# Conditioned transformer block: attention, gated feed-forward, quantized second feed-forward, generated adapter

A Trainium2 kernel in raw Bass, and a series of changes to it. Each change is traced through the code, then its result is given.

The kernel runs in consecutive blocks over 2048 tokens: statistics and projections first, attention over quads of heads next, then a pipelined last block over four chunks of 512 tokens. In the last block ACT, DVE and PE each act on their own kinds of step from one common list, built by `schedule()` from 64 G and U matmul slots with smaller steps placed `behind` them. Only semaphore counts, many of them computed from positions in that list by `nth`, order the engines against each other. PSUM banks 0 to 3 form two pairs for G and U, banks 4 and 5 accumulate O, and banks 6 and 7 are shared in turn by the steps in `misc`. Normalized activations are kept as a high and a low float32r half, `n_hi` and `n_lo`, in a two-slot ring indexed by `norm_n`.

## The inputs

The reference program's inputs, by name, type and shape:

~~~text
x: float32 [2, 1024, 256]
cond_256: float32 [2, 64]
L0_cond_attn_gamma_w: float32 [256, 64]
L0_cond_attn_beta_w: float32 [256, 64]
L0_cond_W_q: float32 [256, 256]
L0_cond_W_k: float32 [256, 256]
L0_cond_W_v: float32 [256, 256]
L0_cond_W_o: float32 [256, 256]
L0_cond_attn_alpha_w: float32 [256, 64]
L0_cond_ffn_gamma_w: float32 [256, 64]
L0_cond_ffn_beta_w: float32 [256, 64]
L0_cond_gate_w: float32 [1024, 256]
L0_cond_hidden_w: float32 [1024, 256]
L0_cond_out_w: float32 [256, 1024]
L0_cond_out_b: float32 [256]
L0_cond_ffn_alpha_w: float32 [256, 64]
L1_cond_weight: float32 [256]
L1_cond_bias: float32 [256]
L1_cond_lin_w: float32 [256, 64]
L1_cond_lin_b: float32 [256]
L2_cond_norm_w: float32 [256, 64]
L2_cond_up_w: float32 [2048, 256]
L2_cond_down_w: float32 [256, 1024]
L3_cond_Wd: float32 [128, 256]
L3_cond_bd: float32 [128]
L3_cond_Wu: float32 [256, 128]
L3_cond_bu: float32 [256]
L3_cond_Wdd: float32 [32768, 64]
L3_cond_bdd: float32 [32768]
L3_cond_Wdu: float32 [32768, 64]
L3_cond_bdu: float32 [32768]
~~~

## The kernel

This version passes the check below. Parts that the changes do not touch are left out, as marked.

~~~python
from contextlib import ExitStack
import concourse.bass as bass
from concourse import mybir
F32 = mybir.dt.float32
F32R = mybir.dt.float32r
BF16 = mybir.dt.bfloat16
ALU = mybir.AluOpType
ACT = mybir.ActivationFunctionType
AX = mybir.AxisListType
B, S, D = 2, 1024, 256
T = B * S
P = 128
KD = D // P
CH = 512
NCH = T // CH
HEADS, HD = 16, 16
JH = 4
NQ = HEADS // JH
QUADS = B * NQ
NCOND = 64
HID = 1024
NJ = HID // P
BN = 128
KT = S // P
ROWS = 6 * HD
MROWS = ROWS + 3
SCALE = (HEADS / D) ** 0.5
STEPS = 2 * KT
MAXTILES = JH * KT * 2
RING = 3
UCOLS = (2 * KD * HID + NJ * D) // QUADS
HGROUPS = 16
GW = 4 * CH
MAGIC = 12582912.0
AG, AB, AA, FG, FB, FA, NRM, LIN = range(8)
V_OUTB, V_W, V_B, V_LINB, V_BU, V_BD = range(6)
Q_PARTS, K_PARTS = (0, 1, 2, 0, 1, 0), (0, 0, 0, 1, 1, 2)
NORM = ("N1", "N2", "N3", "W W1", "W2", "W3", "S S1", "S2", "S3", "S4", "S5")
NORM_AT = (0, 0, 1, 2, 2, 3, 4, 4, 5, 5, 6)
LAYER = ("E2", "M M1", "M2", "M3", "V V1", "V2", "V3", "V4", "V5", "R R1", "R2", "R3", "R4", "R5")
LAYER_AT = (-1, 0, 0, 0, 1, 2, 2, 3, 3, 4, 4, 5, 5, 6)
ADAPTER = ("X1", "X2", "L L1 L2", "Y Y1")
ADAPTER_AT = (1, 1, 2, 3)
ORDER = (("G", 0), ("G", 1), ("G", 2), ("U", 0), ("G", 3), ("U", 1), ("U", 2), ("U", 3))
def schedule():
    tiles = CH // P
    first = {part: NJ * n for n, part in enumerate(ORDER)}
    slots = [(kind, c, *((j,) if kind == "G" else (j // 2, j % 2)))
             for kind, c in ORDER for j in range(NJ)]
    behind = [[] for _ in range(len(slots) + NJ)]
    def chain(c, begin, kinds, places):
        for group, at in zip(kinds, places):
            behind[min(begin + at, len(behind) - 1)] += [(kind, c) for kind in group.split()]
    for c in range(NCH):
        for t in range(tiles):
            s = first["U", c] + 2 * t + 1
            behind[s].append(("Q", c, t))
            for kind, lag in (("T", 3), ("D", 4), ("Z", 5)):
                behind[s + lag].append((kind, c, t))
    for c in range(NCH):
        for j in range(NJ):
            s = first["G", c] + j
            behind[s + 1].append(("H", c, j))
            behind[s + 2].append(("O", c, j))
        behind[s + 2] += [("E", c), ("E1", c)]
    for c in range(1, NCH):
        chain(c, first["G", c] - NJ, NORM, NORM_AT)
    for c in range(NCH):
        chain(c, first["U", c] - NJ, LAYER, LAYER_AT)
    for c in range(NCH):
        chain(c, first["U", c] + 2 * tiles + 4, ADAPTER, ADAPTER_AT)
    out = [(kind, 0) for kind in " ".join(NORM).split()]
    for n, steps in enumerate(behind):
        if n < len(slots):
            out.append(slots[n])
        out += steps
    return out
def build(nc, x_in, cond_in, condw_in, vecs_in, w1_in, wo_in, ffn_in, up_in, down_in,
          hyp_in, wd_in, bdd_in, wu_in, bdu_in, ident_in, out):
    ctx = ExitStack()
    with ctx:
        origin = -(-nc.sbuf_base // 32) * 32
        cursor = [origin]
        def place(name, shape, dtype):
            size = 2 if dtype == BF16 else 4
            for n in shape[1:]:
                size *= n
            at = cursor[0]
            cursor[0] += -(-size // 32) * 32
            assert cursor[0] <= nc.sbuf_usable_end, (name, cursor[0])
            return nc.alloc_sbuf_tensor_at(name, list(shape), dtype, offset=at)
        def sem(name):
            return ctx.enter_context(nc.semaphore(name))
        x_t = place("x_t", [P, KD, T], F32)
        mean_w = place("mean_w", [P, P], F32)
        ident32 = place("ident32", [P, P], F32)
        ident16 = place("ident16", [P, P], BF16)
        vecs = place("vecs", [P, 6, KD], F32)
        cv = place("cv", [P, 8, KD, B], F32)
        tar = place("tar", [P, KD, B], F32)
        ln_scale = place("ln_scale", [P, KD], F32)
        ln_bias = place("ln_bias", [P, KD, B], F32)
        norm_s = place("norm_s", [P, KD, B], F32)
        fa_bias = place("fa_bias", [P, KD, B], F32)
        eps = place("eps", [P, 2], F32)
        wmean = place("wmean", [P, 4], F32)
        wo_hi = place("wo_hi", [P, KD, D], F32R)
        wo_lo = place("wo_lo", [P, KD, D], F32R)
        tern = place("tern", [P, NJ, D], BF16)
        wd_hi = place("wd_hi", [P, B, KD, BN], F32R)
        wd_lo = place("wd_lo", [P, B, KD, BN], F32R)
        wu_hi = place("wu_hi", [P, B, D], F32R)
        wu_lo = place("wu_lo", [P, B, D], F32R)
        ffn_at = cursor[0]
# ... lines 115 to 123 left out
        cursor[0] = phase_at
        v_all = place("v_all", [P, QUADS, KT, JH * HD], F32)
        block_at = cursor[0]
        w1_raw = place("w1_raw", [P, KD, 3 * D], F32)
        wo_raw = place("wo_raw", [P, KD, D], F32)
        condw = place("condw", [NCOND, 8 * D], F32)
        cond = place("cond", [NCOND, B], F32)
        down_raw = place("down_raw", [P, NJ, D], F32)
        down_q = place("down_q", [P, NJ, D], F32)
        sq1 = place("sq1", [P, 2, KD, CH], F32)
        sqs1 = place("sqs1", [P, 2, CH], F32)
# ... lines 135 to 140 left out
        cursor[0] = block_at
        q_st = place("q_st", [P, RING, JH * S], BF16)
        k_st = place("k_st", [P, RING, JH * S], BF16)
        probs = place("probs", [P, 2, JH, CH], F32)
        av_sb = place("av_sb", [P, 2, CH], F32)
        v_aug = place("v_aug", [P, KT, JH, 2 * HD], F32)
        hyp_w = place("hyp_w", [P, 2, GW], F32)
        hyp_sb = place("hyp_sb", [P, 2, CH], F32)
        hyp_c = place("hyp_c", [P, 32], F32)
        unit_raw = place("unit_raw", [P, UCOLS], F32)
        tile_max = place("tile_max", [P, MAXTILES], F32)
        neg_max = place("neg_max", [P, P], F32)
        max_parts = place("max_parts", [32, 3, P], BF16)
        max_rem = place("max_rem", [32, P], F32)
        hd = place("hd", [P, B, KD, BN], F32)
        hu = place("hu", [P, B, D], F32)
        wd_raw = place("wd_raw", [P, KD, BN], F32)
        bdd_raw = place("bdd_raw", [P, KD, BN], F32)
        wu_raw = place("wu_raw", [P, D], F32)
        bdu_raw = place("bdu_raw", [P, D], F32)
# ... lines 161 to 164 left out
        o4_lo = place("o4_lo", [P, KD, CH], F32R)
        up_raw = place("up_raw", [P, 2, CH], F32)
        y_sb = up_raw
        up_hi = place("up_hi", [P, KD, 2 * HID], F32R)
        up_lo = place("up_lo", [P, KD, 2 * HID], F32R)
        sq = place("sq", [P, KD, CH], F32)
        sqs = place("sqs", [P, CH], F32)
        std = place("std", [P, CH], F32)
        xn = place("xn", [P, KD, CH], F32)
        n_hi = place("n_hi", [P, 2, KD, CH], F32R)
        n_lo = place("n_lo", [P, 2, KD, CH], F32R)
        act_sb = place("act_sb", [P, 2, CH], F32)
        gf = place("gf", [P, 2, CH], F32)
        g_hi = place("g_hi", [P, 3, CH], F32R)
        g_lo = place("g_lo", [P, 3, CH], F32R)
        ht = place("ht", [P, 2, HID], F32)
        amax = place("amax", [P, 4, 4], F32)
        qb = place("qb", [P, 2, HID], BF16)
        qt = place("qt", [P, NJ, P], BF16)
        ytok = place("ytok", [P, 2, D], F32)
        dnf = place("dnf", [P, CH], F32)
        dn_hi = place("dn_hi", [P, CH], F32R)
        dn_lo = place("dn_lo", [P, CH], F32R)
        osb = place("osb", [P, 2, CH], F32)
        ps = ctx.enter_context(nc.psum_tensor("ps", [P, 8, CH], F32))
        d_qk = nc.dram_tensor("d_qk", (2, 3, QUADS, JH * HD, S), BF16).ap()
        d_o = nc.dram_tensor("d_o", (QUADS, JH * HD, S), F32).ap()
        d_l = nc.dram_tensor("d_l", (QUADS, JH * HD, S), F32).ap()
        d_hyp = nc.dram_tensor("d_hyp", (2 * B, HGROUPS * GW), F32).ap()
        def cs(c):
            return slice(c * CH, (c + 1) * CH)
        def three(pe, dst, pairs, start=True, stop=True):
            n = len(pairs)
            for i, (w_hi, w_lo, x_hi, x_lo) in enumerate(pairs):
                nc.tensor.matmul(dst, w_hi, x_hi, start=start and i == 0, stop=False)
                nc.tensor.matmul(dst, w_lo, x_hi, start=False, stop=False)
                last = nc.tensor.matmul(dst, w_hi, x_lo, start=False, stop=stop and i == n - 1)
            return last
        x_loaded = [sem(f"x_loaded{c}") for c in range(NCH)]
        cond_loaded, w1_loaded, down_loaded = sem("cond_loaded"), sem("w1_loaded"), sem("down_loaded")
# ... lines 205 to 218 left out
        with nc.Block() as block:
# ... lines 220 to 244 left out
            def _(pool):
                nc.gpsimd.memset(mean_w[:], 1.0 / D).then_inc(const_set, 1)
                nc.gpsimd.memset(eps[:, 0:1], 1e-6).then_inc(const_set, 1)
                nc.gpsimd.memset(eps[:, 1:2], 1e-5).then_inc(const_set, 1)
                pool.wait_ge(w_hi_done, 1)
                nc.gpsimd.tensor_tensor(w1_lo[:], w1_raw[:], w1_hi[:].bitcast(F32),
# ... lines 251 to 268 left out
            def _(act):
                def square(c):
                    act.wait_ge(x_loaded[c], 16)
                    if c >= 2:
                        act.wait_ge(sqs1_done, c - 1)
                    nc.scalar.activation(sq1[:, c % 2], x_t[:, :, cs(c)],
                                         ACT.Square).then_inc(sq1_done, 1)
# ... lines 276 to 282 left out
                for c in range(NCH):
# ... lines 284 to 286 left out
                    nc.scalar.activation(std1[:, c % 2], ps[:, c, :], ACT.Sqrt,
                                         bias=eps[:, 0:1]).then_inc(std1_done, 1)
                    act.wait_ge(xn1_done, c + 1)
                    for k in range(KD):
# ... lines 291 to 296 left out
                def mid(c, m):
                    act.wait_ge(rem_done, 4 * c + m + 1)
                    nc.scalar.copy(parts[:, c % 2, m, 1, :], rem[:, m, :]).then_inc(qk_mid, 1)
# ... lines 300 to 313 left out
            def _(dve):
                def sum_squares(c):
                    dve.wait_ge(sq1_done, c + 1)
                    if c >= 2:
                        dve.wait_ge(stat1_ready, c - 1)
                    nc.vector.tensor_tensor(sqs1[:, c % 2], sq1[:, c % 2, 0], sq1[:, c % 2, 1],
                                            ALU.add).then_inc(sqs1_done, 1)
# ... lines 321 to 326 left out
                for c in range(NCH):
                    b = c // 2
                    dve.wait_ge(std1_done, c + 1)
                    nc.vector.reciprocal(rstd1[:, c % 2], std1[:, c % 2]).then_inc(rstd1_done, 1)
                    dve.wait_ge(rstd1_done, c + 1)
                    if c >= 2:
# ... lines 333 to 346 left out
                def ternary():
# ... lines 348 to 354 left out
                    dve.wait_ge(tern_step, 1)
                    nc.vector.reciprocal(wmean[:, 2:3], wmean[:, 1:2]).then_inc(tern_step, 1)
                    dve.wait_ge(tern_step, 2)
                    nc.vector.tensor_scalar(down_q[:], down_raw[:], wmean[:, 2:3], MAGIC,
# ... lines 359 to 459 left out
        CLOSE = STEPS - 4
        AHEAD = MAXTILES - CLOSE * 4
        GEN = (2, 9)
        ST_BANK, AV_BANK, HYP_BANK, MAX_BANK = 0, 4, 5, 6
        STACK_INC = 16 * 2 * len(Q_PARTS)
        def stack(buf, slot, rows, at, width):
            if isinstance(slot, int):
                return buf[0:rows, slot, at:at + width]
            flat = buf[0:rows].rearrange("p r c -> p (r c)")
            return flat[:, bass.ds(slot * (JH * S) + at, width)]
        with nc.Block() as block:
# ... lines 471 to 485 left out
                def load_neg(quad, slot):
                    for g in range(3):
                        flat = q_st[ROWS + g:ROWS + g + 1].rearrange("p r c -> p (r c)")
                        dst = (flat[:, slot * JH * S:(slot + 1) * JH * S] if isinstance(slot, int)
                               else flat[:, bass.ds(slot * (JH * S), JH * S)])
                        sp.dma_start(dst.rearrange("o (r q) -> o r q", q=P),
                                     max_parts[:, g, :]).then_inc(neg_loaded, 16)
                def load_group(group, gi):
                    src = (hyp_in[:, group * GW:(group + 1) * GW] if isinstance(group, int)
                           else hyp_in[:, bass.ds(group * GW, GW)])
                    sp.dma_start(hyp_w[:, gi], src).then_inc(hyp_loaded[gi], 16)
                def store_group(i, gi):
                    sp.wait_ge(hyp_out, 2 * i + gi + 2)
                    for j in range(4):
                        col = (2 * i + gi) * GW + j * CH
                        dst = (d_hyp[:, col:col + CH] if isinstance(i, int)
                               else d_hyp[:, bass.ds(col, CH)])
                        sp.dma_start(dst, hyp_sb[32 * j:32 * j + 2 * B, gi, :]).then_inc(
                            hyp_stored[gi], 16)
                def load_unit(i):
                    src = (ffn_in[:, i * UCOLS:(i + 1) * UCOLS] if isinstance(i, int)
                           else ffn_in[:, bass.ds(i * UCOLS, UCOLS)])
                    sp.dma_start(unit_raw[:], src).then_inc(unit_loaded, 16)
                def store_av(i, c):
                    sp.wait_ge(av_out, 2 * i + c + 2)
                    for j in range(JH):
                        for dram, row in ((d_o, 32 * j), (d_l, 32 * j + HD)):
                            if isinstance(i, int):
                                dst = dram[i, HD * j:HD * (j + 1), cs(c)]
                            else:
                                dst = dram[bass.ds(i, 1), HD * j:HD * (j + 1), cs(c)].rearrange(
                                    "i p t -> (i p) t")
                            sp.dma_start(dst, av_sb[row:row + HD, c, :]).then_inc(
                                av_stored[c], 16)
# ... lines 520 to 603 left out
                def exponentials(i, s):
                    g = i * STEPS + s
                    act.wait_ge(av_done, g + 1)
                    for pair in range(2):
                        act.wait_ge(st_ready, 2 * g + pair + 1)
                        nc.scalar.activation(probs[:, s % 2, 2 * pair:2 * pair + 2, :],
                                             ps[:, ST_BANK + 2 * pair:ST_BANK + 2 * pair + 2, :],
                                             ACT.Exp, scale=SCALE).then_inc(exp_done, 1)
                def sums_out(i, c):
                    act.wait_ge(av_done, i * STEPS + (KT * (c + 1) + 2))
                    act.wait_ge(av_stored[c], i * 128 + 16)
                    nc.scalar.copy(av_sb[:, c, :], ps[:, AV_BANK, :]).then_inc(av_out, 1)
                def generated_out(i, gi):
                    act.wait_ge(hyp_ready, 2 * i + gi + 1)
                    act.wait_ge(hyp_stored[gi], i * 64 + 16)
                    nc.scalar.copy(hyp_sb[:, gi, :], ps[:, HYP_BANK, :]).then_inc(hyp_out, 1)
                def quad_exps(i, last):
                    for s in range(STEPS):
                        if s + 1 < STEPS:
                            exponentials(i, s + 1)
                        elif not last:
                            exponentials(i + 1, 0)
                        if s % KT == KT - 1:
                            sums_out(i, s // KT)
                        if s - 2 in GEN:
                            generated_out(i, s // KT)
# ... lines 630 to 637 left out
            def _(dve):
                def maxima(quad, n0, n1):
                    for n in range(n0, n1):
                        dve.wait_ge(max_ready, quad * MAXTILES + n + 1)
                        nc.vector.reduce_max(tile_max[:, n:n + 1], ps[:, MAX_BANK + n % 2, :],
                                             AX.X).then_inc(max_done, 1)
# ... lines 644 to 693 left out
                for gen, _, _, hi, _ in jobs:
                    nc.vector.tensor_copy(hi, gen).then_inc(gen_step, 1)
                dve.wait_ge(gen_step, 12)
                for gen, _, _, hi, lo in jobs:
# ... lines 698 to 700 left out
            def _(pe):
                def max_tile(quad, slot, n):
                    j, qt_, half = n // (2 * KT), n // 2 % KT, n % 2
                    if not isinstance(quad, int) or quad * MAXTILES + n >= 2:
                        pe.wait_ge(max_done, quad * MAXTILES + (n - 1))
                    nc.tensor.matmul(ps[:, MAX_BANK + n % 2, :],
                                     stack(q_st, slot, ROWS, j * S + qt_ * P, P),
                                     stack(k_st, slot, ROWS, j * S + half * CH, CH),
                                     start=True, stop=True).then_inc(max_ready, 1)
                def transpose_maxima(quad):
                    pe.wait_ge(neg_ready, quad + 1)
                    if not isinstance(quad, int) or quad > 0:
                        pe.wait_ge(hyp_out, 2 * quad + 1)
                    nc.tensor.transpose(ps[:, HYP_BANK, 0:P], neg_max[:],
                                        ident32[:]).then_inc(neg_t_ready, 1)
                def scores(i, slot, s, pair):
                    c, kt = s // KT, s % KT
                    pe.wait_ge(exp_done, (i * STEPS + s) * 2 + (pair + 1))
                    for j in (2 * pair, 2 * pair + 1):
                        last = nc.tensor.matmul(
                            ps[:, ST_BANK + j, :],
                            stack(k_st, slot, MROWS, j * S + kt * P, P),
                            stack(q_st, slot, MROWS, j * S + c * CH, CH),
                            start=True, stop=True)
                    last.then_inc(st_ready, 1)
                def values(i, s, half):
# ... lines 727 to 733 left out
                    if half == 0:
                        if s in (0, 2):
                            pe.wait_ge(v_staged, 2 * i + (1 if s == 0 else 2))
                        if kt == 0:
                            pe.wait_ge(av_out, 2 * i + (c + 1))
# ... lines 739 to 745 left out
                def generate(i, gi):
                    pe.wait_ge(hyp_loaded[gi], 16 * i + 16)
                    pe.wait_ge(hyp_out, 2 * i + (gi + 1))
                    if gi == 0:
                        pe.wait_ge(neg_split, 4 * i + 4)
                    for j in range(4):
                        last = nc.tensor.matmul(ps[32 * j:32 * j + 32, HYP_BANK, :], hyp_c[:],
                                                hyp_w[:, gi, j * CH:(j + 1) * CH],
                                                start=True, stop=True)
                    last.then_inc(hyp_ready, 1)
# ... lines 756 to 806 left out
        hf_done, n_hi_done, n_lo_done = sem("hf_done"), sem("n_hi_done"), sem("n_lo_done")
        g_ready, silu_done, gf_done = sem("g_ready"), sem("silu_done"), sem("gf_done")
        g_hi_done, g_lo_done, out_ready = sem("g_hi_done"), sem("g_lo_done"), sem("out_ready")
        y_out, x2_done, xc_done = sem("y_out"), sem("x2_done"), sem("xc_done")
        x3_done = sem("x3_done")
        u_ready, gelu_done, ht_done = sem("u_ready"), sem("gelu_done"), sem("ht_done")
        q_step, qb_done, t_ready = sem("q_step"), sem("qb_done"), sem("t_ready")
        qt_done, d_ready, y_done = sem("qt_done"), sem("d_ready"), sem("y_done")
# ... lines 815 to 820 left out
        def nth(kinds):
            return {st: n for n, st in enumerate(s for s in steps if s[0] in kinds)}
        stat_n = nth(("S", "M", "V", "R"))
        root_n = nth(("S", "V", "R"))
        norm_n = nth(("S", "R"))
        pair_n = nth(("G", "U"))
        o4_n = nth(("N2", "X1"))
        def tile_no(c, t):
            return (CH // P) * c + t
        def pair_free(st):
            if st[0] == "G":
                return gf_done, NJ * st[1] + st[2] + 1
            return ht_done, 2 * tile_no(st[1], st[2]) + st[3] + 1
        pair_steps = list(pair_n)
        misc = []
        for st in steps:
            kind, c = st[0], st[1]
            tn = tile_no(c, st[2]) if kind in ("T", "D", "Z") else 0
            for f in range(KD if kind in ("W", "Y") else 1):
                root = root_n.get(st, 0) + 1
                free = {
                    "W": (x1_done, 2 * c + f + 1), "M": (xc_done, c + 1),
                    "S": (std_done, root), "V": (std_done, root), "R": (std_done, root),
                    "T": (qt_done, tn + 1), "D": (y_done, tn + 1), "Z": (x4_done, tn + 1),
                    "L": (dnf_done, c + 1), "Y": (osb_done, 2 * c + f + 1),
                }.get(kind)
                if free:
                    misc.append((st, f, free))
        misc_at = {(st, f): n for n, (st, f, _) in enumerate(misc)}
        def misc_bank(st, f=0):
            return 6 + misc_at[st, f] % 2
        def norm_read(n):
            kind, c = list(norm_n)[n]
            return (g_ready, NJ * (c + 1)) if kind == "S" else (u_ready, 2 * tile_no(c + 1, 0))
        def o4_read(n):
            kind, c = list(o4_n)[n]
            return (w_ready, 2 * c + 2) if kind == "N2" else (l1_ready, c + 1)
        def sq_read(n):
            st = list(root_n)[n]
            return (n_lo_done, 2 * norm_n[st] + 2) if st in norm_n else (sqs_done, stat_n[st] + 1)
        with nc.Block() as block:
            @block.sync
            def _(sp):
                def load_chunk(c):
                    if c:
                        sp.wait_ge(o4_lo_done, o4_n["N2", c - 1] + 1)
                    b, half = c // 2, c % 2
                    for k in range(KD):
                        for dst, dram in ((o_c, d_o), (l_c, d_l)):
                            rows = dram[b * NQ + 2 * k:b * NQ + 2 * k + 2, :, cs(half)]
                            sp.dma_start(dst[:, k, :], rows.rearrange("i r t -> (i r) t")).then_inc(
                                ol_loaded, 16)
# ... lines 873 to 894 left out
            def _(pool):
                for u in range(8):
                    k, q = u // 4, u % 4
                    pool.wait_ge(up_loaded[u % 2], 16 * (u // 2 + 1))
                    nc.gpsimd.tensor_copy(up_hi[:, k, q * CH:(q + 1) * CH],
                                          up_raw[:, u % 2]).then_inc(up_hi_done, 1)
                    pool.wait_ge(up_hi_done, u + 1)
                    nc.gpsimd.tensor_tensor(up_lo[:, k, q * CH:(q + 1) * CH], up_raw[:, u % 2],
                                            up_hi[:, k, q * CH:(q + 1) * CH].bitcast(F32),
                                            ALU.subtract).then_inc(up_lo_done, 1)
            @block.scalar
            def _(act):
                def square(st_next):
                    n = root_n[st_next]
                    if n:
                        act.wait_ge(*sq_read(n - 1))
                    nc.scalar.activation(sq[:], x_t[:, :, cs(st_next[1])],
                                         ACT.Square).then_inc(sq_done, 1)
                def free_act_sb(st):
                    u = pair_n[st]
                    if u >= 2:
                        act.wait_ge(*pair_free(pair_steps[u - 2]))
                    return act_sb[:, u % 2], ps[:, 2 * (u % 2) + (st[0] == "U"), :]
                for st in steps:
                    kind, c = st[0], st[1]
                    b = c // 2
                    if kind in ("N2", "X1"):
# ... lines 922 to 924 left out
                        if kind == "N2":
                            act.wait_ge(onorm_done, c + 1)
                            nc.scalar.copy(o4_hi[:], o_c[:]).then_inc(o4_hi_done, 1)
                        else:
                            act.wait_ge(x4_done, 4 * c + 4)
                            nc.scalar.copy(o4_hi[:], x_t[:, :, cs(c)]).then_inc(o4_hi_done, 1)
# ... lines 931 to 933 left out
                    elif kind == "M2":
                        act.wait_ge(xc_done, c + 1)
                        square(("V", c))
                    elif kind == "V4":
                        act.wait_ge(x3_done, 2 * c + 2)
                        square(("R", c))
                    elif kind in ("S1", "V1", "R1"):
                        stat = (kind[0], c)
                        act.wait_ge(stat_ready, stat_n[stat] + 1)
                        if root_n[stat]:
                            act.wait_ge(scaled_done, root_n[stat])
                        e = 1 if kind == "V1" else 0
                        nc.scalar.activation(std[:], ps[:, misc_bank(stat), :], ACT.Sqrt,
                                             bias=eps[:, e:e + 1]).then_inc(std_done, 1)
                    elif kind in ("S4", "R4"):
                        act.wait_ge(scaled_done, root_n[kind[0], c] + 1)
                        n = norm_n[kind[0], c]
                        if n >= 2:
                            act.wait_ge(*norm_read(n - 2))
                        for k in range(KD):
                            if kind == "S4":
                                nc.scalar.activation(
                                    n_hi[:, n % 2, k], xn[:, k], ACT.Identity,
                                    bias=cv[:, FB, k, b:b + 1],
                                    scale=cv[:, FG, k, b:b + 1]).then_inc(n_hi_done, 1)
                            else:
                                nc.scalar.activation(
                                    n_hi[:, n % 2, k], xn[:, k], ACT.Identity,
                                    scale=norm_s[:, k, b:b + 1]).then_inc(n_hi_done, 1)
                    elif kind == "G":
                        n = NJ * c + st[2]
                        dst, src = free_act_sb(st)
                        act.wait_ge(g_ready, n + 1)
                        nc.scalar.activation(dst, src, ACT.Silu).then_inc(silu_done, 1)
                    elif kind == "H":
                        n = NJ * c + st[2]
                        act.wait_ge(gf_done, n + 1)
                        if n >= 3:
                            act.wait_ge(out_ready, n - 2)
                        nc.scalar.copy(g_hi[:, n % 3], gf[:, n % 2]).then_inc(g_hi_done, 1)
                    elif kind == "E":
                        act.wait_ge(out_ready, NJ * c + NJ)
                        if c:
                            act.wait_ge(x2_done, 2 * c)
                        else:
                            act.wait_ge(up_lo_done, 8)
                        for f in range(KD):
                            nc.scalar.activation(y_sb[:, f], ps[:, 4 + f, :], ACT.Identity,
                                                 bias=fa_bias[:, f, b:b + 1],
                                                 scale=cv[:, FA, f, b:b + 1]).then_inc(y_out, 1)
                    elif kind == "U":
                        n = 2 * tile_no(c, st[2]) + st[3]
                        dst, src = free_act_sb(st)
                        act.wait_ge(u_ready, n + 1)
                        nc.scalar.activation(dst, src, ACT.Gelu).then_inc(gelu_done, 1)
                    elif kind == "T":
                        n = tile_no(c, st[2])
                        act.wait_ge(t_ready, n + 1)
                        if n:
# ... lines 993 to 995 left out
                    elif kind == "D":
                        n = tile_no(c, st[2])
                        act.wait_ge(d_ready, n + 1)
                        if n >= 2:
                            act.wait_ge(z_ready, n - 1)
                        nc.scalar.activation(ytok[:, n % 2], ps[:, misc_bank(st), 0:D],
                                             ACT.Identity,
                                             scale=amax[:, n % 4, 3:4]).then_inc(y_done, 1)
                    elif kind == "L1":
# ... lines 1005 to 1009 left out
            @block.vector
            def _(dve):
                def sum_squares(st_next):
                    dve.wait_ge(sq_done, root_n[st_next] + 1)
                    dve.wait_ge(stat_ready, stat_n[st_next]) if stat_n[st_next] else None
                    nc.vector.tensor_tensor(sqs[:], sq[:, 0], sq[:, 1],
                                            ALU.add).then_inc(sqs_done, 1)
                def scaled(stat, dst):
                    n = root_n[stat]
                    dve.wait_ge(rstd_done, n + 1)
                    nc.vector.tensor_tensor(dst, x_t[:, :, cs(stat[1])],
                                            std[:].unsqueeze(1).broadcast_to([P, KD, CH]),
                                            ALU.mult).then_inc(scaled_done, 1)
                    dve.wait_ge(scaled_done, n + 1)
                for st in steps:
                    kind, c = st[0], st[1]
                    b = c // 2
                    xc = x_t[:, :, cs(c)]
                    if kind == "N1":
                        dve.wait_ge(ol_loaded, 64 * c + 64)
                        nc.vector.reciprocal(l_c[:], l_c[:]).then_inc(linv_done, 1)
                        dve.wait_ge(linv_done, c + 1)
                        nc.vector.tensor_tensor(o_c[:], o_c[:], l_c[:],
# ... lines 1033 to 1043 left out
                        for f in range(KD):
                            dve.wait_ge(w_ready, 2 * c + f + 1)
                            nc.vector.scalar_tensor_tensor(
                                xc[:, f], ps[:, misc_bank(("W", c), f), :], cv[:, AA, f, b:b + 1],
                                xc[:, f], ALU.mult, ALU.add).then_inc(x1_done, 1)
                    elif kind == "W3":
                        sum_squares(("S", c))
                    elif kind == "M3":
                        sum_squares(("V", c))
                    elif kind == "V5":
                        sum_squares(("R", c))
                    elif kind in ("S2", "V2", "R2"):
                        dve.wait_ge(std_done, root_n[kind[0], c] + 1)
                        nc.vector.reciprocal(std[:], std[:]).then_inc(rstd_done, 1)
                    elif kind == "M1":
                        dve.wait_ge(stat_ready, stat_n["M", c] + 1)
                        nc.vector.tensor_tensor(
                            xc, xc,
                            ps[:, misc_bank(("M", c)), :].unsqueeze(1).broadcast_to([P, KD, CH]),
                            ALU.subtract).then_inc(xc_done, 1)
                    elif kind == "V3":
                        scaled(("V", c), xc)
                        for k in range(KD):
                            nc.vector.tensor_scalar(xc[:, k], xc[:, k], ln_scale[:, k:k + 1],
                                                    ln_bias[:, k, b:b + 1], ALU.mult,
                                                    ALU.add).then_inc(x3_done, 1)
                    elif kind in ("S3", "R3"):
                        n = norm_n[kind[0], c]
                        if n:
                            dve.wait_ge(n_hi_done, 2 * n)
                        scaled((kind[0], c), xn[:])
                        for k in range(KD):
                            if kind == "S3":
                                nc.vector.tensor_scalar(sq[:, k], xn[:, k],
                                                        cv[:, FG, k, b:b + 1],
                                                        cv[:, FB, k, b:b + 1], ALU.mult,
                                                        ALU.add).then_inc(hf_done, 1)
                            else:
                                nc.vector.tensor_scalar(sq[:, k], xn[:, k],
                                                        norm_s[:, k, b:b + 1], None,
                                                        ALU.mult).then_inc(hf_done, 1)
                    elif kind in ("S5", "R5"):
                        n = norm_n[kind[0], c]
                        for k in range(KD):
                            dve.wait_ge(hf_done, 2 * n + k + 1)
                            dve.wait_ge(n_hi_done, 2 * n + k + 1)
                            nc.vector.tensor_tensor(n_lo[:, n % 2, k], sq[:, k],
                                                    n_hi[:, n % 2, k].bitcast(F32),
                                                    ALU.subtract).then_inc(n_lo_done, 1)
                    elif kind == "G":
                        n = NJ * c + st[2]
                        dve.wait_ge(silu_done, n + 1)
                        if n >= 2:
                            dve.wait_ge(g_lo_done, n - 1)
                        u = pair_n[st] % 2
                        nc.vector.tensor_tensor(gf[:, n % 2], act_sb[:, u], ps[:, 2 * u + 1, :],
                                                ALU.mult).then_inc(gf_done, 1)
                    elif kind == "H":
                        n = NJ * c + st[2]
                        dve.wait_ge(gf_done, n + 1)
                        dve.wait_ge(g_hi_done, n + 1)
# ... lines 1105 to 1118 left out
                    elif kind == "U":
                        t, jj = st[2], st[3]
                        n = 2 * tile_no(c, t) + jj
                        dve.wait_ge(gelu_done, n + 1)
                        u = pair_n[st] % 2
                        nc.vector.tensor_tensor(ht[:, t % 2, cs(jj)], act_sb[:, u],
                                                ps[:, 2 * u, :], ALU.mult).then_inc(ht_done, 1)
                    elif kind == "Q":
                        t = st[2]
                        n = tile_no(c, t)
                        h, a = ht[:, t % 2, :], amax[:, n % 4]
                        dve.wait_ge(ht_done, 2 * n + 2)
# ... lines 1131 to 1137 left out
                        dve.wait_ge(q_step, 7 * n + 2)
                        nc.vector.reciprocal(a[:, 2:3], a[:, 1:2]).then_inc(q_step, 1)
                        nc.vector.tensor_scalar(a[:, 3:4], a[:, 1:2], wmean[:, 1:2], 1.0 / 127.0,
                                                ALU.mult, ALU.mult).then_inc(q_step, 1)
# ... lines 1142 to 1180 left out
            def _(pe):
                def take_misc(st, f=0):
                    n = misc_at[st, f]
                    if n >= 2:
                        pe.wait_ge(*misc[n - 2][2])
                    return ps[:, misc_bank(st, f), :]
                def take_pair(st):
                    u = pair_n[st]
                    if u >= 2:
                        pe.wait_ge(*pair_free(pair_steps[u - 2]))
                    return ps[:, 2 * (u % 2), :], ps[:, 2 * (u % 2) + 1, :]
                for st in steps:
                    kind, c = st[0], st[1]
# ... lines 1194 to 1204 left out
                        pe.wait_ge(sqs_done, stat_n[st] + 1)
                        nc.tensor.matmul(dst, mean_w[:], sqs[:], start=True,
                                         stop=True).then_inc(stat_ready, 1)
                    elif kind == "G":
                        j = st[2]
                        banks = take_pair(st)
                        if j == 0:
                            pe.wait_ge(n_hi_done, 2 * norm_n["S", c] + 2)
                            pe.wait_ge(n_lo_done, 2 * norm_n["S", c] + 2)
                        n = norm_n["S", c] % 2
                        for which in range(2):
                            pairs = []
                            for k in range(KD):
                                at = k * 2 * HID + which * HID + j * P
                                pairs.append((ffn_hi[:, at:at + P], ffn_lo[:, at:at + P],
                                              n_hi[:, n, k], n_lo[:, n, k]))
                            last = three(pe, banks[which], pairs)
                        last.then_inc(g_ready, 1)
                    elif kind == "O":
                        j = st[2]
                        n = NJ * c + j
                        pe.wait_ge(g_hi_done, n + 1)
                        pe.wait_ge(g_lo_done, n + 1)
                        if c and j == 0:
                            pe.wait_ge(y_out, 2 * c)
                        for f in range(KD):
                            at = KD * 2 * HID + j * D + f * P
                            last = three(pe, ps[:, 4 + f, :], [
                                (ffn_hi[:, at:at + P], ffn_lo[:, at:at + P], g_hi[:, n % 3],
                                 g_lo[:, n % 3])], start=j == 0, stop=j == NJ - 1)
                        last.then_inc(out_ready, 1)
                    elif kind == "U":
                        t, jj = st[2], st[3]
                        if (t, jj) == (0, 0):
                            pe.wait_ge(n_hi_done, 2 * norm_n["R", c] + 2)
                            pe.wait_ge(n_lo_done, 2 * norm_n["R", c] + 2)
                            if c == 0:
                                pe.wait_ge(up_lo_done, 8)
                        banks = take_pair(st)
                        ts = slice(t * P, (t + 1) * P)
                        n = norm_n["R", c] % 2
                        for which in range(2):
                            us = slice(which * HID + jj * CH, which * HID + (jj + 1) * CH)
                            last = three(pe, banks[which], [
                                (n_hi[:, n, k, ts], n_lo[:, n, k, ts], up_hi[:, k, us],
                                 up_lo[:, k, us]) for k in range(KD)])
                        last.then_inc(u_ready, 1)
                    elif kind == "T":
                        n = tile_no(c, st[2])
                        dst = take_misc(st).bitcast(BF16)
                        pe.wait_ge(qb_done, n + 1)
                        for j in range(NJ):
                            last = nc.tensor.transpose(dst[:, j * P:(j + 1) * P],
                                                       qb[:, n % 2, j * P:(j + 1) * P], ident16[:])
                        last.then_inc(t_ready, 1)
                    elif kind == "D":
                        n = tile_no(c, st[2])
                        dst = take_misc(st)
                        pe.wait_ge(qt_done, n + 1)
                        for j in range(NJ):
                            last = nc.tensor.matmul(dst[:, 0:D], qt[:, j], tern[:, j],
                                                    start=j == 0, stop=j == NJ - 1)
                        last.then_inc(d_ready, 1)
                    elif kind == "Z":
                        n = tile_no(c, st[2])
                        dst = take_misc(st)
                        pe.wait_ge(y_done, n + 1)
# ... lines 1272 to 1296 left out
    def halves(a):
        return np.ascontiguousarray(a.reshape(KD, P, -1).transpose(1, 0, 2))
    def quads(w):
        return w.reshape(NQ, JH, HD, D).transpose(0, 2, 1, 3).reshape(D, D)
# ... lines 1301 to 1327 left out
def kernel(**inputs):
# ... lines 1329 to 1333 left out
    for name, a in laid_out(**{k: np.asarray(v) for k, v in inputs.items()}).items():
        a = np.ascontiguousarray(a)
        arrays[f"in_{name}"] = a
        args.append(nc.dram_tensor(f"in_{name}", a.shape, mybir.dt.from_np(a.dtype),
                                   kind="ExternalInput").ap())
    y = nc.dram_tensor("out_y", (D, T), F32, kind="ExternalOutput").ap()
# ... lines 1340 to 1343 left out
~~~

## The check

Each version is built for the chip and then run in the instruction-level simulator with its race detector on. The run must end, and the outputs must be finite and agree with the reference within bounds. A version can fail by a data race (a PSUM bank conflict among them), a semaphore race, a deadlock, NaN or inf, wrong values, a read of memory that it has not written, or a refusal by the build. The simulator fills memory that was never written with NaN and refuses most reads of bytes that still belong to an earlier tile.

## Change 1, to the kernel above

~~~diff
--- before.py
+++ after.py
@@ -171,12 +171,14 @@
         sqs = place("sqs", [P, CH], F32)
         std = place("std", [P, CH], F32)
         xn = place("xn", [P, KD, CH], F32)
-        n_hi = place("n_hi", [P, 2, KD, CH], F32R)
-        n_lo = place("n_lo", [P, 2, KD, CH], F32R)
+        h2_hi = place("h2_hi", [P, KD, CH], F32R)
+        h2_lo = place("h2_lo", [P, KD, CH], F32R)
         act_sb = place("act_sb", [P, 2, CH], F32)
         gf = place("gf", [P, 2, CH], F32)
         g_hi = place("g_hi", [P, 3, CH], F32R)
         g_lo = place("g_lo", [P, 3, CH], F32R)
+        h3_hi = place("h3_hi", [P, KD, CH], F32R)
+        h3_lo = place("h3_lo", [P, KD, CH], F32R)
         ht = place("ht", [P, 2, HID], F32)
         amax = place("amax", [P, 4, 4], F32)
         qb = place("qb", [P, 2, HID], BF16)
@@ -849,9 +851,6 @@
         misc_at = {(st, f): n for n, (st, f, _) in enumerate(misc)}
         def misc_bank(st, f=0):
             return 6 + misc_at[st, f] % 2
-        def norm_read(n):
-            kind, c = list(norm_n)[n]
-            return (g_ready, NJ * (c + 1)) if kind == "S" else (u_ready, 2 * tile_no(c + 1, 0))
         def o4_read(n):
             kind, c = list(o4_n)[n]
             return (w_ready, 2 * c + 2) if kind == "N2" else (l1_ready, c + 1)
@@ -947,18 +946,18 @@
                                              bias=eps[:, e:e + 1]).then_inc(std_done, 1)
                     elif kind in ("S4", "R4"):
                         act.wait_ge(scaled_done, root_n[kind[0], c] + 1)
-                        n = norm_n[kind[0], c]
-                        if n >= 2:
-                            act.wait_ge(*norm_read(n - 2))
+                        if c:
+                            act.wait_ge(*((g_ready, NJ * c) if kind == "S4" else
+                                          (u_ready, 2 * tile_no(c, 0))))
                         for k in range(KD):
                             if kind == "S4":
                                 nc.scalar.activation(
-                                    n_hi[:, n % 2, k], xn[:, k], ACT.Identity,
+                                    h2_hi[:, k], xn[:, k], ACT.Identity,
                                     bias=cv[:, FB, k, b:b + 1],
                                     scale=cv[:, FG, k, b:b + 1]).then_inc(n_hi_done, 1)
                             else:
                                 nc.scalar.activation(
-                                    n_hi[:, n % 2, k], xn[:, k], ACT.Identity,
+                                    h3_hi[:, k], xn[:, k], ACT.Identity,
                                     scale=norm_s[:, k, b:b + 1]).then_inc(n_hi_done, 1)
                     elif kind == "G":
                         n = NJ * c + st[2]
@@ -1084,11 +1083,11 @@
                                                         ALU.mult).then_inc(hf_done, 1)
                     elif kind in ("S5", "R5"):
                         n = norm_n[kind[0], c]
+                        hi, lo = (h2_hi, h2_lo) if kind == "S5" else (h3_hi, h3_lo)
                         for k in range(KD):
                             dve.wait_ge(hf_done, 2 * n + k + 1)
                             dve.wait_ge(n_hi_done, 2 * n + k + 1)
-                            nc.vector.tensor_tensor(n_lo[:, n % 2, k], sq[:, k],
-                                                    n_hi[:, n % 2, k].bitcast(F32),
+                            nc.vector.tensor_tensor(lo[:, k], sq[:, k], hi[:, k].bitcast(F32),
                                                     ALU.subtract).then_inc(n_lo_done, 1)
                     elif kind == "G":
                         n = NJ * c + st[2]
@@ -1211,13 +1210,12 @@
                         if j == 0:
                             pe.wait_ge(n_hi_done, 2 * norm_n["S", c] + 2)
                             pe.wait_ge(n_lo_done, 2 * norm_n["S", c] + 2)
-                        n = norm_n["S", c] % 2
                         for which in range(2):
                             pairs = []
                             for k in range(KD):
                                 at = k * 2 * HID + which * HID + j * P
                                 pairs.append((ffn_hi[:, at:at + P], ffn_lo[:, at:at + P],
-                                              n_hi[:, n, k], n_lo[:, n, k]))
+                                              h2_hi[:, k], h2_lo[:, k]))
                             last = three(pe, banks[which], pairs)
                         last.then_inc(g_ready, 1)
                     elif kind == "O":
@@ -1242,11 +1240,10 @@
                                 pe.wait_ge(up_lo_done, 8)
                         banks = take_pair(st)
                         ts = slice(t * P, (t + 1) * P)
-                        n = norm_n["R", c] % 2
                         for which in range(2):
                             us = slice(which * HID + jj * CH, which * HID + (jj + 1) * CH)
                             last = three(pe, banks[which], [
-                                (n_hi[:, n, k, ts], n_lo[:, n, k, ts], up_hi[:, k, us],
+                                (h3_hi[:, k, ts], h3_lo[:, k, ts], up_hi[:, k, us],
                                  up_lo[:, k, us]) for k in range(KD)])
                         last.then_inc(u_ready, 1)
                     elif kind == "T":
~~~

The change replaces the two-slot `n_hi`/`n_lo` ring with separate single buffers, `h2_hi`/`h2_lo` for S steps and `h3_hi`/`h3_lo` for R steps, and has S4 and R4 wait on the previous chunk's matmuls. Two things are to be checked: whether every read of a buffer precedes its next overwrite, and whether PE reaches the awaited `g_ready` and `u_ready` counts without needing a later ACT step.

S4 of chunk c writes `h2_hi` after `g_ready` 8c, the count that closes all G steps of the chunk before, and R4 writes `h3_hi` after `u_ready` 8c, which does the same for U. S5 and R5 write the `lo` halves after `n_hi_done`, which those activations raise. Every read precedes its overwrite.

`ORDER` puts U of chunk 2 in slots 48 to 55. R4 of chunk 3 is in `behind[53]`, ahead of X1 and X2 of chunk 1, and waits for `u_ready` 24, raised by PE in slot 55. PE brings it to 23 in slot 54, then meets L of chunk 1 in `behind[54]`.

`misc` lists Z of tile 8, T of tile 9, then that L, so `take_misc` waits for `x4_done` 9. DVE reaches that Z only past X2 of chunk 1. The lines of X2 are left out, but it must be the low half of the o4 split, which follows the high half and so needs `o4_hi_done` 6. X1 of chunk 1, sixth in `o4_n`, raises it on ACT, behind the waiting R4. ACT waits for PE, PE for DVE, DVE for ACT.

Verdict: it deadlocks.

Result: the version deadlocked.

~~~text
DeadlockException: Deadlock detected!
simulate(): machine quiescent with 10 timeline(s) still parked — deadlock:
  Core 0: DVE waits for ACT, ACT waits for PE, PE waits for DVE.
  The program has branches, so an instruction said to be still to come may never run.
  Core 0: DVE is stuck at I-5481 (TensorTensor, kernel.py:1040): o4_hi_done (Sem171) is 5 and must be >= 6. ACT I-4701 (TensorCopy, kernel.py:929) would add 1, but comes 3 instructions after I-4697, where ACT is stuck; 2 more instructions would add to it.
  Core 0: ACT is stuck at I-4697 (Activation, kernel.py:959): u_ready (Sem194) is 23 and must be >= 24. PE I-7007 (Matmult, kernel.py:203) would add 1, but comes 18 instructions after I-6988, where PE is stuck; 8 more instructions would add to it.
[cut]
~~~

## Change 2, to the kernel above

~~~diff
--- before.py
+++ after.py
@@ -1016,6 +1016,8 @@
                                             ALU.add).then_inc(sqs_done, 1)
                 def scaled(stat, dst):
                     n = root_n[stat]
+                    dve.wait_ge(std_done, n + 1)
+                    nc.vector.reciprocal(std[:], std[:]).then_inc(rstd_done, 1)
                     dve.wait_ge(rstd_done, n + 1)
                     nc.vector.tensor_tensor(dst, x_t[:, :, cs(stat[1])],
                                             std[:].unsqueeze(1).broadcast_to([P, KD, CH]),
@@ -1050,18 +1052,15 @@
                         sum_squares(("S", c))
                     elif kind == "M3":
                         sum_squares(("V", c))
-                    elif kind == "V5":
+                    elif kind == "V4":
                         sum_squares(("R", c))
-                    elif kind in ("S2", "V2", "R2"):
-                        dve.wait_ge(std_done, root_n[kind[0], c] + 1)
-                        nc.vector.reciprocal(std[:], std[:]).then_inc(rstd_done, 1)
                     elif kind == "M1":
                         dve.wait_ge(stat_ready, stat_n["M", c] + 1)
                         nc.vector.tensor_tensor(
                             xc, xc,
                             ps[:, misc_bank(("M", c)), :].unsqueeze(1).broadcast_to([P, KD, CH]),
                             ALU.subtract).then_inc(xc_done, 1)
-                    elif kind == "V3":
+                    elif kind == "V2":
                         scaled(("V", c), xc)
                         for k in range(KD):
                             nc.vector.tensor_scalar(xc[:, k], xc[:, k], ln_scale[:, k:k + 1],
~~~

The change moves the DVE reciprocal of `std` into `scaled`, drops the S2/V2/R2 branch, and runs the V3 work at V2 and the V5 work at V4. Two things are to be checked: whether `rstd_done` rises exactly once per `scaled` call, before the multiply reads `std`, and whether DVE's V2 and V4 waits depend only on ACT and PE steps that can already run.

`root_n` numbers twelve S, V and R statistics, and `scaled` is entered once for each, at S3, V2 or R3, in that order. Call n waits for `std_done` n + 1, issues one reciprocal with `.then_inc(rstd_done, 1)`, and waits for `rstd_done` n + 1 before the multiply. That wait supplies the same-engine write-to-read ordering which the Trainium skill's VectorE page says the pipeline drain does not give. ACT refills `std` only after `act.wait_ge(scaled_done, root_n[stat])`, so each multiply is finished with it.

`LAYER_AT` gives V2 and V3 offset 2, and V4 and V5 offset 3. `chain` appends each pair side by side, so the V work keeps its place in DVE's order. V2 needs `std_done` from ACT's V1 at offset 1, which needs PE's V statistic, fed by DVE's M3 at offset 0.

At V4, ACT waits for `x3_done` 2c + 2, raised by the two `tensor_scalar` operations of V2, then squares. DVE's `sum_squares` waits for that `sq_done`. Each wait points backwards in the list or at ACT's V4, which itself waits for V2 and, through `sq_read`, for M3, both earlier.

Verdict: it passes the check.

Result: the version passed the check.

## Change 3, to the kernel above

~~~diff
--- before.py
+++ after.py
@@ -171,12 +171,14 @@
         sqs = place("sqs", [P, CH], F32)
         std = place("std", [P, CH], F32)
         xn = place("xn", [P, KD, CH], F32)
-        n_hi = place("n_hi", [P, 2, KD, CH], F32R)
-        n_lo = place("n_lo", [P, 2, KD, CH], F32R)
+        h2_hi = place("h2_hi", [P, KD, CH], F32R)
+        h2_lo = place("h2_lo", [P, KD, CH], F32R)
         act_sb = place("act_sb", [P, 2, CH], F32)
         gf = place("gf", [P, 2, CH], F32)
         g_hi = place("g_hi", [P, 3, CH], F32R)
         g_lo = place("g_lo", [P, 3, CH], F32R)
+        h3_hi = place("h3_hi", [P, KD, CH], F32R)
+        h3_lo = place("h3_lo", [P, KD, CH], F32R)
         ht = place("ht", [P, 2, HID], F32)
         amax = place("amax", [P, 4, 4], F32)
         qb = place("qb", [P, 2, HID], BF16)
@@ -953,12 +955,12 @@
                         for k in range(KD):
                             if kind == "S4":
                                 nc.scalar.activation(
-                                    n_hi[:, n % 2, k], xn[:, k], ACT.Identity,
+                                    h2_hi[:, k], xn[:, k], ACT.Identity,
                                     bias=cv[:, FB, k, b:b + 1],
                                     scale=cv[:, FG, k, b:b + 1]).then_inc(n_hi_done, 1)
                             else:
                                 nc.scalar.activation(
-                                    n_hi[:, n % 2, k], xn[:, k], ACT.Identity,
+                                    h3_hi[:, k], xn[:, k], ACT.Identity,
                                     scale=norm_s[:, k, b:b + 1]).then_inc(n_hi_done, 1)
                     elif kind == "G":
                         n = NJ * c + st[2]
@@ -1084,11 +1086,11 @@
                                                         ALU.mult).then_inc(hf_done, 1)
                     elif kind in ("S5", "R5"):
                         n = norm_n[kind[0], c]
+                        hi, lo = (h2_hi, h2_lo) if kind == "S5" else (h3_hi, h3_lo)
                         for k in range(KD):
                             dve.wait_ge(hf_done, 2 * n + k + 1)
                             dve.wait_ge(n_hi_done, 2 * n + k + 1)
-                            nc.vector.tensor_tensor(n_lo[:, n % 2, k], sq[:, k],
-                                                    n_hi[:, n % 2, k].bitcast(F32),
+                            nc.vector.tensor_tensor(lo[:, k], sq[:, k], hi[:, k].bitcast(F32),
                                                     ALU.subtract).then_inc(n_lo_done, 1)
                     elif kind == "G":
                         n = NJ * c + st[2]
@@ -1211,13 +1213,12 @@
                         if j == 0:
                             pe.wait_ge(n_hi_done, 2 * norm_n["S", c] + 2)
                             pe.wait_ge(n_lo_done, 2 * norm_n["S", c] + 2)
-                        n = norm_n["S", c] % 2
                         for which in range(2):
                             pairs = []
                             for k in range(KD):
                                 at = k * 2 * HID + which * HID + j * P
                                 pairs.append((ffn_hi[:, at:at + P], ffn_lo[:, at:at + P],
-                                              n_hi[:, n, k], n_lo[:, n, k]))
+                                              h2_hi[:, k], h2_lo[:, k]))
                             last = three(pe, banks[which], pairs)
                         last.then_inc(g_ready, 1)
                     elif kind == "O":
@@ -1242,11 +1243,10 @@
                                 pe.wait_ge(up_lo_done, 8)
                         banks = take_pair(st)
                         ts = slice(t * P, (t + 1) * P)
-                        n = norm_n["R", c] % 2
                         for which in range(2):
                             us = slice(which * HID + jj * CH, which * HID + (jj + 1) * CH)
                             last = three(pe, banks[which], [
-                                (n_hi[:, n, k, ts], n_lo[:, n, k, ts], up_hi[:, k, us],
+                                (h3_hi[:, k, ts], h3_lo[:, k, ts], up_hi[:, k, us],
                                  up_lo[:, k, us]) for k in range(KD)])
                         last.then_inc(u_ready, 1)
                     elif kind == "T":
~~~

The change replaces the `n_hi`/`n_lo` ring with single `h2_hi`/`h2_lo` buffers for S steps and `h3_hi`/`h3_lo` for R steps, leaving the `norm_read(n - 2)` wait as it was. Two things are to be checked: whether that wait covers the G matmuls that last read `h2_hi` and `h2_lo`, and whether it covers the U matmuls that last read `h3_hi` and `h3_lo`.

`norm_n` follows list order: S0, S1, S2, R0, S3, R1, R2, R3. S4 of chunk 1 has n = 1 and skips `if n >= 2`, so it waits for `scaled_done` alone. It stands in `behind[5]`, where ACT has passed its own G branch for slot 5 and so has seen `g_ready` 6. The G steps of slots 6 and 7, twelve matmuls each, still read chunk 0 from `h2_hi[:, k]` and `h2_lo[:, k]`.

PE needs `gf_done` 5 and 6 for those slots, and can be inside slot 7 when ACT stores chunk 1 into `h2_hi`. No semaphore orders that write after the reads, so it is a data race. S4 of chunk 2 repeats it: n = 2 asks for `g_ready` 8 while G of chunk 1 runs to 16.

R4 of chunk 1, n = 5, asks for `u_ready` 8, all of U of chunk 0. R4 of chunk 2, n = 6, asks for `g_ready` 32, which says nothing of U of chunk 1, and R4 of chunk 3 asks for `u_ready` 16 where 24 closes U of chunk 2. `h3_hi` is unguarded too, but slot 5 comes first.

Verdict: it fails with a data race.

Result: the version failed with a data race.

~~~text
RaceCondition: Single-core race (core 0)
WRITE(h2_hi_120) without proper synchronization with prior op READ(h2_hi_120) which is PE instruction #2353, but this WRITE is only synchronized with PE instructions through #2321.
Prior Instruction I-5820 :  PE Matmult out=[dt.float32@ps_set+1536:[[4096, 128], [1, 512]]] in=[dt.float32r@h2_hi_120_set:[[1024, 128], [1, 512]], dt.float32r@ffn_lo_70_set+1920:[[6144, 128], [1, 128]]] start_tensor_calc=False stop_tensor_calc=False tile_size=(128, 128) tile_position=(0, 0) 
Current Instruction I-4310 : ACT Activation wait:S[scaled_done]>=2 out=[dt.float32r@h2_hi_120_set:[[1024, 128], [1, 512]]] in=[dt.float32@xn_119_set:[[1024, 128], [1, 512]], dt.float32@cv_54_set+16:[[32, 128], [1, 1]], dt.float32@cv_54_set+12:[[32, 128], [1, 1]], 0] func=ActivationFunctionType.Identity  update:S[n_hi_done]++1
~~~

## Change 4, to the kernel above

~~~diff
--- before.py
+++ after.py
@@ -849,9 +849,6 @@
         misc_at = {(st, f): n for n, (st, f, _) in enumerate(misc)}
         def misc_bank(st, f=0):
             return 6 + misc_at[st, f] % 2
-        def norm_read(n):
-            kind, c = list(norm_n)[n]
-            return (g_ready, NJ * (c + 1)) if kind == "S" else (u_ready, 2 * tile_no(c + 1, 0))
         def o4_read(n):
             kind, c = list(o4_n)[n]
             return (w_ready, 2 * c + 2) if kind == "N2" else (l1_ready, c + 1)
@@ -947,9 +944,9 @@
                                              bias=eps[:, e:e + 1]).then_inc(std_done, 1)
                     elif kind in ("S4", "R4"):
                         act.wait_ge(scaled_done, root_n[kind[0], c] + 1)
-                        n = norm_n[kind[0], c]
-                        if n >= 2:
-                            act.wait_ge(*norm_read(n - 2))
+                        if c:
+                            act.wait_ge(*((g_ready, NJ * c) if kind == "S4" else
+                                          (u_ready, 2 * tile_no(c, 0))))
                         for k in range(KD):
                             if kind == "S4":
                                 nc.scalar.activation(
~~~

The change removes `norm_read` and has S4 and R4 wait for the previous chunk's `g_ready` or `u_ready` count, while `n_hi` and `n_lo` remain two-slot rings. Two things are to be checked: whether PE can reach each awaited count without needing a later ACT step, and whether each slot's previous reader, of either kind, has finished before the overwrite.

S4 of chunk 1 stands in `behind[5]` and waits for `g_ready` 8, raised in slot 7. PE needs `gf_done` 6 there, from slot 5, and `g_hi_done` 5 for the O before it, from the H in `behind[5]`. ACT has issued its parts of both, so this wait ends. A later one does not: R4 of chunk 3 in `behind[53]` wants `u_ready` 24 from slot 55, after L of chunk 1, whose o4 comes from X1 of chunk 1, behind that R4 on ACT.

The diff also deletes `n = norm_n[kind[0], c]`, while the store keeps `n_hi[:, n % 2, k]`. In `behind[5]` the last binding is H's `n = NJ * c + st[2]`, which is 4, so chunk 1 goes to slot 0. That slot's old G readers are closed by `g_ready` 8.

DVE still computes n = 1, and S5 in `behind[6]` reads `n_hi[:, 1, 0]`. S5 of chunk 0 reads slot 0, so an S4 that served it left slot 1 unwritten. S5 reads bytes that this phase never wrote, long before slot 53.

Verdict: it reads memory that it has not written, or goes out of bounds.

Result: the version read memory that it had not written, or went out of bounds.

~~~text
RuntimeError: Attempt to read data for sbuf tensor n_hi_120 (id: 77) accessed memory that's potentially conflicting with
  - probs_92 (line 91, 
~~~
